# Cross-attention with residual, then a capacity-limited top-2 mixture of eight experts

A Trainium2 kernel in raw Bass, and a series of changes to it. Each change is traced through the code, then its result is given.

For each of 16 batches the kernel normalises `x`, attends over a 192-wide context, adds the residual, normalises again and routes every token to two of eight experts. PE, ACT, DVE and Pool all follow one list, `TIMELINE`, and semaphores order them against each other; most matmul results rotate through three work banks of PSUM. The normalised rows, with token number and gates, wait in `row`, and their destinations in `picki`, both rotating over three slots; Pool scatters them by indirect DMA into the HBM table, counting on `scatter0` to `scatter2`, 64 counts per batch. After all scatters an expert loop loads 640 rows per expert, applies the two layers with a Gelu between, weighs the result by the gate and adds it into `out_rows`. Products that need more precision than one float32r pass are built from high and low parts.

## The inputs

The reference program's inputs, by name, type and shape:

~~~text
x: float32 [16, 256, 256]
ctx_768: float32 [16, 256, 192]
L0_xattn_w_q: float32 [256, 1024]
L0_xattn_w_k: float32 [192, 1024]
L0_xattn_w_v: float32 [192, 1024]
L0_xattn_w_o: float32 [1024, 256]
L0_xattn_b_o: float32 [256]
L0_ffn_router_w: float32 [256, 8]
L0_ffn_router_b: float32 [8]
L0_ffn_w1: float32 [8, 256, 1024]
L0_ffn_b1: float32 [8, 1024]
L0_ffn_w2: float32 [8, 1024, 256]
L0_ffn_b2: float32 [8, 256]
~~~

## The kernel

This version passes the check below. Parts that the changes do not touch are left out, as marked.

~~~python
from contextlib import ExitStack
import concourse.bass as bass
from concourse import mybir
F32 = mybir.dt.float32
F32R = mybir.dt.float32r
BF16 = mybir.dt.bfloat16
I32 = mybir.dt.int32
ALU = mybir.AluOpType
ACT = mybir.ActivationFunctionType
AX = mybir.AxisListType
P = 128
B, S, D = 16, 256, 256
CD = 192
HD = 64
INNER = 1024
PAIRS = INNER // P
ST = S // P
DC = D // P
NE, HID = 8, 1024
HC = HID // P
N = B * S
CAP = -(-N * 5 // (NE * 4))
ET = CAP // P
EPS = 1e-5
SCALE = HD ** -0.5
BIG = 65536.0
ID, GATE = D, D + 1
ROW = D + 1 + NE
HALF = CAP // 2
PERIODS = B * PAIRS // 2
PER_B = PAIRS // 2
UNITS = 4
XRING = 4
TURNS = -(-ET // 2)
TURN_AFTER = (3, 5, 7)
WSPLITS = 4
SPLITS = [(0, 0, 256), (1, 0, 256), (0, 256, 512), (1, 256, 512), (0, 512, 1024), (1, 512, 1024)]
VSPLITS = [(2, 0, 512), (2, 512, 1024), (3, 0, 512), (3, 512, 1024)]
assert CAP == ET * P and CAP % 2 == 0 and HALF <= 512
def timeline():
    def steps(names, n):
        return [(name, n) for name in names.split()]
# ... lines 43 to 51 left out
    for m in range(1, PERIODS - 2):
        b, r = divmod(m, PER_B)
        out += steps("scores max0 max1 exp0 exp1", m)
        if r == 1 and 3 <= b:
            out += [("rank", b - 3)]
        if r == 1 and 2 <= b:
            out += [("x2add", ST * (b - 2) + 1)]
        out += [("split_lo", 5)] if m == 1 else []
        out += steps("max2 max3", m)
        out += steps(pv, m - 2) if m >= 2 else []
        if 3 <= b:
            out += {0: [("bias", b - 3)], 2: [("slot", b - 3)]}.get(r, [])
        if r == 1 and 2 <= b:
            out += steps("ln2_stats ln2_root", b - 2) + steps(q, m + 1) + steps(half[1], m - 1)
        else:
            out += steps(half[1], m - 1) + (steps("ln1_stats ln1_root", 1) if m == 1 else []) + steps(q, m + 1)
        if 3 <= b:
            out += {0: [("shift", b - 3)], 2: [("keys", b - 3)]}.get(r, [])
        out += steps("turn0 copy0", m - 1) + [("exp2", m)] + steps(k, m + 1) + steps(half[0], m)
        out += steps("turn1 copy1", m - 1) + steps("exp3 v", m)
        if r == 0 and b + 1 < B:
# ... lines 73 to 83 left out
            out += steps(xt, b + 1)
        if r == 2 and 2 <= b:
            out += steps("x2t x2t_sb", b - 2)
        if r == 2 and b + 2 < B:
            out += steps("ln1_stats ln1_root", b + 2)
        if r == 2 and 1 <= b:
            out += steps("o x2add", ST * (b - 1))
        if r == 0 and 2 <= b:
            out += [("o", ST * (b - 2) + 1)]
        if r == 3 and 2 <= b:
            out += [("logits", b - 2)]
        out += steps("turn3 copy3", m - 1)
        if r == 1 and 3 <= b:
            out += [("pos", b - 3)]
    c, d, e, m = B - 3, B - 2, B - 1, PERIODS - 2
    out += [*steps("scores max0 max1 exp0 exp1 max2 max3", m), *steps(pv, m - 2), ("slot", c - 1),
            *steps(half[1], m - 1), *steps(q, m + 1), ("keys", c - 1), *steps("turn0 copy0", m - 1), ("exp2", m),
            *steps(k, m + 1), *steps("x2t x2t_sb", c), *steps(half[0], m), *steps("turn1 copy1", m - 1),
            *steps("exp3 v", m), *steps("logits bias shift", c), *steps(half[1], m), *steps("turn2 copy2", m - 1),
            ("v_sb", m), *steps("o", ST * d), *steps("gate_exp gate", c), ("w_hi", 0), ("w_hi", 1),
            ("x2add", ST * d), ("rank", c), *steps("turn3 copy3", m - 1)]
    m += 1
    out += [("w_lo", 0), ("w_lo", 1), *steps("scores max0 max1 exp0 exp1 max2 max3", m), ("pv", m - 2), ("pos", c),
            ("a_hi", m - 2), *steps("turn0 copy0", m - 1), ("exp2", m), *steps("pick scatter", c - 1),
            ("a_lo", m - 2), *steps("turn1 copy1", m - 1), ("exp3", m), *steps(half[0], m),
            *steps("turn2 copy2", m - 1), *steps("turn3 copy3", m - 1), *steps("v v_sb", m), *steps("slot keys", c),
            *steps("turn0 copy0", m), *steps("turn1 copy1", m), *steps(half[1], m), ("o", ST * d + 1),
            ("pick", c), ("x2add", ST * d + 1), *steps("ln2_stats ln2_root", d), *steps(pv, m - 1),
            *steps("turn2 copy2", m), *steps("turn3 copy3", m), *steps(pv, m), ("ln2", d),
            ("w_hi", 2), ("w_hi", 3), *steps("o x2add", ST * e), *steps("o x2add", ST * e + 1),
            *steps("ln2_stats ln2_root", e), ("scatter", c), *steps("x2t x2t_sb logits", d), ("warm", 14),
            *steps("bias shift gate_exp gate", d), ("ln2", e), ("rank", d), *steps("x2t x2t_sb", e),
            *steps("pos slot keys", d), ("logits", e), ("warm", 18), *steps("bias shift gate_exp", e),
            *steps("pick scatter", d), *steps("gate rank pos slot keys pick scatter", e),
            ("w_lo", 2), ("w_lo", 3), ("warm", 90)]
    assert len(set(out)) == len(out)
    return out
def w_piece(w, cut):
    n = w.shape[1] // (WSPLITS // 2)
    return w[:, cut * n:(cut + 1) * n, :]
TIMELINE = timeline()
WORK_BANKS = 3
TURN_BANK = (4, 0, 1, 4)
WORKS = [(s, n) for s, n in TIMELINE if s in ("xt", "q", "k", "v", "pv", "o", "x2t", "logits", "pos")]
WORK_READ = {"xt": "xt_lo", "q": "q_lo", "k": "k_lo", "v": "v_sb", "pv": "a_lo", "o": "x2", "x2t": "x2t_sb",
             "logits": "biased", "pos": "slots"}
def build(nc, x, ctxt, wq, wk, wv, wo, bo, rw, rb, w1, b1, w2, b2, out):
    es = ExitStack()
    with es:
        sems = {}
        def sem(name):
            if name not in sems:
                sems[name] = es.enter_context(nc.semaphore("s_" + name))
            return sems[name]
        def sb(stack, name, shape, dt=F32):
            return stack.enter_context(nc.sbuf_tensor(name, [P, *shape], dt))
        psum = es.enter_context(nc.psum_tensor("psum", [P, 8, 512], F32))
        table = nc.dram_tensor("slot_table", [NE * CAP, ROW], F32, kind="Internal").ap()
# ... lines 142 to 161 left out
        probt = sb(rest, "probt", [2, UNITS, ST, S])
        early = ExitStack()
        sb(early, "before_wo", [PAIRS, S])
        wo_raw = sb(early, "wo_raw", [2, PAIRS // 2, D])
        sb(early, "before_blank", [PAIRS, S])
        blank = sb(early, "blank", [ET, ROW])
        early.close()
        ah, al = (sb(rest, n, [2, PAIRS, S], F32R) for n in ("ah", "al"))
        x2 = sb(rest, "x2", [2, ST, D])
        row = sb(rest, "row", [3, ST, ROW])
        x2t = sb(rest, "x2t", [DC, S])
        bo_all = sb(rest, "bo_all", [D])
        rwt = sb(rest, "rwt", [DC, NE])
        rb_all = sb(rest, "rb_all", [NE])
        upto = sb(rest, "upto", [P], BF16)
        ones = sb(rest, "ones", [P], BF16)
        lower = sb(rest, "lower", [NE, NE])
        slot0i = sb(rest, "slot0i", [NE], I32)
        slot0 = sb(rest, "slot0", [NE])
# ... lines 181 to 189 left out
        shifted, newton, power = (sb(rest, n, [ST]) for n in ("shifted", "newton", "power"))
        logit, lexp, gates = (sb(rest, n, [ST, NE]) for n in ("logit", "lexp", "gates"))
        lmax, lsum, linv = (sb(rest, n, [ST]) for n in ("lmax", "lsum", "linv"))
        above, equal = (sb(rest, n, [ST, NE, NE]) for n in ("above", "equal"))
        rank, slot, valid, lowkey, highkey = (sb(rest, n, [ST, NE])
                                              for n in ("rank", "slot", "valid", "lowkey", "highkey"))
        chosen = sb(rest, "chosen", [ST, NE], BF16)
        before = sb(rest, "before", [NE], BF16)
        pick, same = (sb(rest, n, [2, ST]) for n in ("pick", "same"))
        picki = sb(rest, "picki", [3, 2, ST], I32)
        rest.close()
        first.close()
        late = es.enter_context(ExitStack())
        w1r, w2r = sb(late, "w1r", [DC, HID]), sb(late, "w2r", [HC, D])
        w1h, w1l, w2h, w2l = [], [], [], []
        for r in range(2):
            w1h.append(sb(late, f"w1h{r}", [DC, HID], F32R))
            w1l.append(sb(late, f"w1l{r}", [DC, HID], F32R))
            w2h.append(sb(late, f"w2h{r}", [HC, D], F32R))
# ... lines 209 to 220 left out
        def piece(which, lo, hi, place):
            if which == 3:
                half, part = lo // 512, slice(lo // P, hi // P)
                return wo_raw[:, half, :, :], woh[:, part, :], wol[:, part, :]
            return (place.rearrange("p (k n) -> p k n", k=2), (wqh, wkh, wvh)[which][:, :, lo:hi],
                    (wql, wkl, wvl)[which][:, :, lo:hi])
        def pieces(at):
            return piece(*SPLITS[at], raw[at])
        def vpieces(at):
            return piece(*VSPLITS[at], vraw[at % 2])
        out_rows = out
        block = es.enter_context(nc.Block())
        def all_scattered(eng):
            for r in range(3):
                eng.wait_ge(sem(f"scatter{r}"), 16 * 2 * ST * ((B + 2 - r) // 3))
        def all_stored(eng):
            eng.wait_ge(sem("spare_clear"), 16)
            for r in range(2):
                eng.wait_ge(sem(f"x2_out{r}"), 16 * B // 2)
        def rows_ready(eng, e, u):
            if e == 0:
                eng.wait_ge(sem(f"rows_first{u}"), 16)
            else:
                eng.wait_ge(sem(f"rows_in{e % 2}"), 16 * ((e + 1) // 2))
        @block.sync
        def _(sp):
            def load_x(b):
                if b >= XRING:
                    sp.wait_ge(sem("x2"), ST * (b - XRING + 1))
                sp.dma_start(xin[:, b % XRING, :, :], x[b].rearrange("(t p) d -> p t d", p=P))\
                  .then_inc(sem(f"x_in{b % XRING}"), 16)
            def load_ctx(b):
                if b >= 2:
                    sp.wait_ge(sem("ctx"), b - 1)
                cols = slice(b * S, (b + 1) * S)
                sp.dma_start(c0[:, b % 2, :], ctxt[0:P, cols]).then_inc(sem(f"ctx_in{b % 2}"), 16)
                for h in range(2):
                    sp.dma_start(c1[h * HD:(h + 1) * HD, b % 2, :], ctxt[P:CD, cols])\
                      .then_inc(sem(f"ctx_in{b % 2}"), 16)
            def load_piece(which, lo, hi, dst, done):
# ... lines 261 to 265 left out
                else:
                    sp.dma_start(dst[:, 0, :], w[0:P, lo:hi]).then_inc(sem(done), 16)
                    for h in range(2):
                        sp.dma_start(dst[h * HD:(h + 1) * HD, 1, :], w[P:CD, lo:hi]).then_inc(sem(done), 16)
            def load_split(at):
                load_piece(*SPLITS[at], pieces(at)[0], f"w_in{at}")
            def load_vsplit(at):
                load_piece(*VSPLITS[at], vpieces(at)[0], f"v_in{at}")
# ... lines 274 to 289 left out
            sp.dma_start(rb_all[:, :], rb.partition_broadcast(P)).then_inc(sem("const_in"), 16)
            sp.dma_start(rwt[:, :, :], rw.rearrange("(k p) n -> p k n", p=P)).then_inc(sem("const_in"), 16)
            sp.dma_start(b1t[:, :, :], b1).then_inc(sem("b1_in"), 16)
            load_ctx(2)
# ... lines 294 to 299 left out
            def load_w(e):
                if e >= 1:
                    sp.wait_ge(sem("wsplit_hi"), WSPLITS * e)
                    sp.wait_ge(sem("wsplit_lo"), WSPLITS * e)
                sp.dma_start(w1r[:, :, :], w1[e].rearrange("(k p) n -> p k n", p=P)).then_inc(sem("w1_in"), 16)
                sp.dma_start(w2r[:, :, :], w2[e].rearrange("(k p) n -> p k n", p=P)).then_inc(sem("w2_in"), 16)
            def load_rows(e):
                if e == 0:
                    for u in range(TURNS):
                        s0, s1 = 2 * u, min(2 * u + 2, ET)
                        sp.dma_start(rows[:, 0, s0:s1, :],
                                     table[s0 * P:s1 * P, :].rearrange("(s p) w -> p s w", p=P))\
                          .then_inc(sem(f"rows_first{u}"), 16)
                    return
                if e >= 2:
                    sp.wait_ge(sem("y"), ET * (e - 1))
                sp.dma_start(rows[:, e % 2, :, :],
                             table[e * CAP:(e + 1) * CAP, :].rearrange("(s p) w -> p s w", p=P))\
                  .then_inc(sem(f"rows_in{e % 2}"), 16)
            for b in range(B):
                if b + 3 < B:
                    load_ctx(b + 3)
                sp.wait_ge(sem("x2"), ST * (b + 1))
                if b + XRING < B:
                    load_x(b + XRING)
                sp.dma_start(out_rows[b * S:(b + 1) * S, :].rearrange("(t p) d -> p t d", p=P),
                             x2[:, b % 2, :, :]).then_inc(sem(f"x2_out{b % 2}"), 16)
                if b == B - 3:
                    sp.wait_ge(sem("q"), PERIODS)
                    load_w(0)
            all_scattered(sp)
            all_stored(sp)
            load_rows(0)
            sp.dma_start(b2_all[:, :, :], b2.partition_broadcast(P)).then_inc(sem("b2_in"), 16)
            load_rows(1)
            load_w(1)
            load_rows(2)
            for e in range(2, NE):
                load_w(e)
                if e + 1 < NE:
# ... lines 340 to 342 left out
        def _(pool):
            done = [0]
            def link(ins):
                done[0] += 1
                ins.then_inc(sem("pool"), 1)
                pool.wait_ge(sem("pool"), done[0])
            def link_as(name, ins):
                ins.then_inc(sem(name), 1)
                told[name] = told.get(name, 0) + 1
                pool.wait_ge(sem(name), told[name])
# ... lines 353 to 355 left out
            link_as("ident", pool.affine_select(out=ident[:, :], in_=ident[:, :], compare_op=ALU.not_equal,
                                                fill=1.0, base=0, pattern=[[-1, P]], channel_multiplier=1))
            def ctx(b):
                p = b % 2
                pool.wait_ge(sem(f"ctx_in{p}"), 48 * (b // 2 + 1))
                if b >= 2:
                    pool.wait_ge(sem("k"), 4 * (b - 1))
                    pool.wait_ge(sem("v"), 4 * (b - 1))
                link(pool.tensor_copy(c1s[0:HD, p, :], c1[0:HD, p, :]))
                link(pool.tensor_copy(c1t[HD:P, :], c1[HD:P, p, :]))
                link(pool.tensor_copy(c0h[:, p, :], c0[:, p, :]))
                link(pool.tensor_tensor(c1s[HD:P, p, :], c1[HD:P, p, :], c1t[HD:P, :].bitcast(F32), ALU.subtract))
                link_as("ctx", pool.tensor_tensor(c0l[:, p, :], c0[:, p, :], c0h[:, p, :].bitcast(F32),
                                                  ALU.subtract))
            def inverse_root(which, n):
# ... lines 371 to 379 left out
                link_as(f"{which}_rstd", pool.tensor_tensor(root, root, newton[:, :], ALU.mult))
            def vsplit(w):
                pool.wait_ge(sem(f"v_in{w}"), 48 if VSPLITS[w][0] == 2 else 16)
                whole, head, rest_ = vpieces(w)
                link(pool.tensor_copy(head, whole))
                pool.tensor_tensor(rest_, whole, head.bitcast(F32), ALU.subtract).then_inc(sem("vsplit"), 1)
            def split_w(piece):
                part, cut = divmod(piece, WSPLITS // 2)
                pool.wait_ge(sem("wsplit_hi"), piece + 1)
                pool.tensor_tensor(w_piece((w1l, w2l)[part][0], cut), w_piece((w1r, w2r)[part], cut),
                                   w_piece((w1h, w2h)[part][0], cut).bitcast(F32), ALU.subtract)\
                    .then_inc(sem("wsplit_lo"), 1)
            def residual(b):
                pool.wait_ge(sem("const_in"), 48)
                pool.wait_ge(sem("ln1"), b + 1)
                for t in range(ST):
                    link_as("residual", pool.tensor_tensor(xin[:, b % XRING, t, :], xin[:, b % XRING, t, :],
                                                           bo_all[:, :], ALU.add))
            def constants():
                link(pool.memset(upto[:, :], 1.0))
                link(pool.affine_select(out=upto[:, :], in_=upto[:, :], compare_op=ALU.is_ge, fill=0.0, base=0,
# ... lines 401 to 411 left out
                link(pool.memset(blank[:, :, :], 0.0))
                link_as("blank", pool.tensor_copy(blank[:, :, ID], dumpi[:, :]))
            def slots(b):
                if b == 0:
                    pool.wait_ge(sem("table_clear"), 16 * NE)
                pool.wait_ge(sem("picks"), b + 1)
                for k in range(2):
                    for t in range(ST):
                        pool.indirect_dma_start(
                            out=table, out_offset=bass.IndirectOffsetOnAxis(ap=picki[:, b % 3, k, t:t + 1], axis=0),
                            in_=row[:, b % 3, t, :], in_offset=None, bounds_check=NE * CAP - 1,
                            oob_is_err=False).then_inc(sem(f"scatter{b % 3}"), 16)
            moving = []
            for stage, n in TIMELINE:
                if moving and stage in ("ctx", "ln1_root", "ln2_root", "vsplit", "constants", "residual", "w_lo"):
                    for b in moving:
                        pool.wait_ge(sem(f"scatter{b % 3}"), 16 * 2 * ST * (b // 3 + 1))
                    moving.clear()
                if stage == "scatter":
                    moving.append(n)
                if stage == "ctx":
                    ctx(n)
                if stage in ("ln1_root", "ln2_root"):
                    inverse_root(stage[:3], n)
                if stage == "vsplit":
                    vsplit(n)
                if stage == "constants":
                    constants()
                if stage == "residual":
# ... lines 441 to 446 left out
            for e in range(NE):
# ... lines 448 to 450 left out
                for s in range(ET):
                    pool.wait_ge(sem("y"), ET * e + s + 1)
                    pool.indirect_dma_start(
                        out=out_rows, out_offset=bass.IndirectOffsetOnAxis(ap=rowi[:, e % 2, s:s + 1], axis=0),
                        in_=y[:, e % 2, s, :], in_offset=None, bounds_check=N + CAP - 1, oob_is_err=True,
                        compute_op=ALU.add).then_inc(sem("added"), 16)
        @block.tensor
        def _(pe):
            work = {w: n for n, w in enumerate(WORKS)}
            def bank(stage, n):
                at = work[stage, n]
                if at >= WORK_BANKS:
                    s, m = WORKS[at - WORK_BANKS]
                    pe.wait_ge(sem(WORK_READ[s]), m + 1)
                return psum[:, 5 + at % WORK_BANKS, :]
            def products(dst, terms):
                for j, (lhs, rhs) in enumerate(terms):
                    mm = pe.matmul(dst, lhs, rhs, start=(j == 0), stop=(j == len(terms) - 1))
                return mm
            def warm(at):
                for j in range(at):
                    pe.transpose(psum[:, 4, j % 4 * P:(j % 4 + 1) * P], ident[:, :], ident[:, :])
            def xt(b):
                dst = bank("xt", b)
                pe.wait_ge(sem("ln1"), b + 1)
                for k in range(DC):
                    for t in range(ST):
                        mm = pe.transpose(dst[:, k * S + t * P:k * S + (t + 1) * P],
                                          xn[:, t, k * P:(k + 1) * P], ident[:, :])
                mm.then_inc(sem("xt"), 1)
# ... lines 481 to 531 left out
            def turn(m, u):
# ... lines 533 to 539 left out
                for qb in range(ST):
                    for kb in range(ST):
                        mm = pe.transpose(psum[:, TURN_BANK[u], kb * S + qb * P:kb * S + (qb + 1) * P],
                                          prob[:, m % 2, u, qb, kb * P:(kb + 1) * P], ident[:, :])
                mm.then_inc(sem("turn"), 1)
            def pv(m):
                b, c = divmod(2 * m, PAIRS)
                dst = bank("pv", m)
                pe.wait_ge(sem("v_sb"), 4 * b + (2 if c < PAIRS // 2 else 4))
                pe.wait_ge(sem("probt"), UNITS * (m + 1))
                for cc in range(2):
                    for kb in range(ST):
                        for h in range(2):
                            cols = slice((2 * (c + cc) + h) * HD, (2 * (c + cc) + h + 1) * HD)
                            mm = pe.matmul(dst[h * HD:(h + 1) * HD, cc * S:(cc + 1) * S], v[:, b % 2, kb, cols],
                                           probt[:, m % 2, 2 * cc + h, kb, :], start=(kb == 0), stop=(kb == ST - 1))
                mm.then_inc(sem("pv"), 1)
            def o(n):
                b, t = divmod(n, ST)
                dst, tt = bank("o", n), slice(t * P, (t + 1) * P)
                pe.wait_ge(sem("a_lo"), PER_B * (b + 1) - 1)
                if n == 0:
                    pe.wait_ge(sem("vsplit"), 4)
                for c in range(PAIRS):
                    if c == PAIRS - 2:
                        pe.wait_ge(sem("a_lo"), PER_B * (b + 1))
                    for j, (a, w) in enumerate(((ah, woh), (ah, wol), (al, woh))):
                        mm = pe.matmul(dst[:, 0:D], a[:, b % 2, c, tt], w[:, c, :], start=(c == 0 and j == 0),
                                       stop=(c == PAIRS - 1 and j == 2))
                mm.then_inc(sem("o"), 1)
            def x2t_(b):
                dst = bank("x2t", b)
                pe.wait_ge(sem("ln2"), b + 1)
                for k in range(DC):
                    for t in range(ST):
                        mm = pe.transpose(dst[:, k * S + t * P:k * S + (t + 1) * P],
                                          row[:, b % 3, t, k * P:(k + 1) * P], ident[:, :])
                mm.then_inc(sem("x2t"), 1)
            def logits(b):
                dst = bank("logits", b)
                pe.wait_ge(sem("x2t_sb"), b + 1)
                for t in range(ST):
                    mm = products(dst[:, t * NE:(t + 1) * NE],
                                  [(x2t[:, k, t * P:(t + 1) * P], rwt[:, k, :]) for k in range(DC)])
                mm.then_inc(sem("logits"), 1)
            def pos(b):
                dst = bank("pos", b)
                pe.wait_ge(sem("chosen"), b + 1)
                products(dst[:, 0:NE], [(upto[:, :], chosen[:, 0, :]), (ones[:, :], before[:, :])])
                products(dst[:, NE:2 * NE], [(upto[:, :], chosen[:, 1, :]), (ones[:, :], chosen[:, 0, :]),
                                             (ones[:, :], before[:, :])]).then_inc(sem("pos"), 1)
            pe.wait_ge(sem("ident"), 1)
            steps = dict(warm=warm, xt=xt, q=q, k=k, v=v_, scores=scores, pv=pv, o=o, x2t=x2t_, logits=logits, pos=pos,
                         turn0=lambda m: turn(m, 0), turn1=lambda m: turn(m, 1), turn2=lambda m: turn(m, 2),
# ... lines 594 to 597 left out
            def turn_rows(e, u):
# ... lines 599 to 602 left out
                for s in range(2 * u, min(2 * u + 2, ET)):
                    for kk in range(DC):
                        col = (s - 2 * u) * D + kk * P
                        mm = pe.transpose(psum[:, 6 + at % 2, col:col + P],
                                          rows[:, e % 2, s, kk * P:(kk + 1) * P], ident[:, :])
                mm.then_inc(sem("turn_rows"), 1)
            def up(e):
                r = e % 2
                pe.wait_ge(sem("buf_lo"), TURNS * (e + 1) - (e == 0))
                pe.wait_ge(sem("wsplit_lo"), WSPLITS * e + WSPLITS // 2)
                for j in range(HC):
# ... lines 614 to 617 left out
                    for half in range(2):
# ... lines 619 to 621 left out
                        mm = products(psum[:, 2 * (at % 2) + half, 0:HALF],
                                      [(w[:, kk, cols], a[:, r, kk, hs]) for kk in range(DC)
                                       for w, a in ((w1h[r], bufh), (w1h[r], bufl), (w1l[r], bufh))])
                    mm.then_inc(sem("up"), 1)
                    if e + 1 < NE and j in TURN_AFTER:
                        turn_rows(e + 1, TURN_AFTER.index(j))
# ... lines 628 to 650 left out
        def _(act):
            copy = lambda dst, src, **kw: act.activation(dst, src, ACT.Copy, **kw)
            def work_bank(stage, n):
                return psum[:, 5 + WORKS.index((stage, n)) % WORK_BANKS, :]
            def split(w):
                act.wait_ge(sem(f"w_in{w}"), 48 if SPLITS[w][0] in (1, 2) else 16)
                whole, head, _ = pieces(w)
                copy(head, whole).then_inc(sem("split_hi"), 1)
            def xt(b):
                act.wait_ge(sem("xt"), b + 1)
                if b >= 2:
                    act.wait_ge(sem("q"), 4 * (b - 1))
                copy(xth[:, b % 2, :, :], work_bank("xt", b).rearrange("p (k s) -> p k s", k=DC))\
                    .then_inc(sem("xt_hi"), 1)
            def q(n):
                act.wait_ge(sem("q"), n + 1)
                if n >= 2:
                    act.wait_ge(sem("scores"), 4 * (n - 1))
                copy(qh[:, n % 2, :, :], work_bank("q", n).rearrange("p (c s) -> p c s", c=2), scale=SCALE)\
                    .then_inc(sem("q_hi"), 1)
            def k(n):
                act.wait_ge(sem("k"), n + 1)
                if n >= 2:
                    act.wait_ge(sem("scores"), 4 * (n - 1))
                copy(kh[:, n % 2, :, :], work_bank("k", n).rearrange("p (c s) -> p c s", c=2))\
                    .then_inc(sem("k_hi"), 1)
# ... lines 677 to 686 left out
            def exps(m, u):
                act.wait_ge(sem("max"), UNITS * m + u + 1)
                if m == 1 and u == 0:
                    act.wait_ge(sem("vsplit"), 1)
                if m >= 2:
                    act.wait_ge(sem("turn"), UNITS * (m - 2) + u + 1)
# ... lines 693 to 697 left out
            def turn(m, u):
# ... lines 699 to 701 left out
                if m >= 2:
                    act.wait_ge(sem("pv"), m - 1)
                copy(probt[:, m % 2, u, :, :], psum[:, TURN_BANK[u], :].rearrange("p (k s) -> p k s", k=ST))\
                    .then_inc(sem("probt"), 1)
            def pv(m):
                b, c = divmod(2 * m, PAIRS)
                act.wait_ge(sem("pv"), m + 1)
                if m == PER_B:
                    act.wait_ge(sem("vsplit"), 4)
                if b >= 2:
                    act.wait_ge(sem("o"), ST * (b - 1))
                copy(ah[:, b % 2, c:c + 2, :], work_bank("pv", m).rearrange("p (c s) -> p c s", c=2))\
                    .then_inc(sem("a_hi"), 1)
            def x2t_(b):
                act.wait_ge(sem("x2t"), b + 1)
                if b >= 1:
                    act.wait_ge(sem("logits"), b)
                copy(x2t[:, :, :], work_bank("x2t", b).rearrange("p (k s) -> p k s", k=DC))\
                    .then_inc(sem("x2t_sb"), 1)
            def gate(b):
                act.wait_ge(sem("shifted"), b + 1)
                act.activation(lexp[:, :, :], logit[:, :, :], ACT.Exp).then_inc(sem("gate_exp"), 1)
            def split_w(e, piece):
                r, part, cut = e % 2, *divmod(piece, WSPLITS // 2)
                if e == 0:
                    act.wait_ge(sem(("k", "v")[part]), (PERIODS, 4 * B)[part])
                act.wait_ge(sem(("w1_in", "w2_in")[part]), 16 * (e + 1))
                if e >= 2:
                    act.wait_ge(sem("down"), ET * (e - 1))
                if e == 1 and piece == 0:
                    act.wait_ge(sem("slots"), B)
                    all_scattered(act)
                    all_stored(act)
                copy(w_piece((w1h, w2h)[part][r], cut), w_piece((w1r, w2r)[part], cut))\
                    .then_inc(sem("wsplit_hi"), 1)
            steps = dict(split_hi=split, xt_hi=xt, q_hi=q, k_hi=k, v_sb=v_, a_hi=pv, x2t_sb=x2t_, gate_exp=gate,
                         w_hi=lambda piece: split_w(0, piece),
                         exp0=lambda m: exps(m, 0), exp1=lambda m: exps(m, 1), exp2=lambda m: exps(m, 2),
                         exp3=lambda m: exps(m, 3), copy0=lambda m: turn(m, 0), copy1=lambda m: turn(m, 1),
                         copy2=lambda m: turn(m, 2), copy3=lambda m: turn(m, 3))
            for stage, n in TIMELINE:
# ... lines 743 to 757 left out
            for e in range(NE):
                for j in range(HC):
# ... lines 760 to 763 left out
                    act.activation(hid[:, at % 2, :].rearrange("p (a s) -> p a s", a=2),
                                   psum[:, 2 * (at % 2):2 * (at % 2) + 2, 0:HALF], ACT.Gelu,
                                   bias=b1t[:, e, j:j + 1]).then_inc(sem("gelu"), 1)
                    if e + 1 < NE and j in TURN_AFTER:
                        turn_rows(e + 1, TURN_AFTER.index(j))
# ... lines 769 to 772 left out
        def _(dve):
            done = [0]
            def link(ins):
                done[0] += 1
                ins.then_inc(sem("dve"), 1)
                dve.wait_ge(sem("dve"), done[0])
            def work_bank(stage, n):
                return psum[:, 5 + WORKS.index((stage, n)) % WORK_BANKS, :]
            def rest_of(dst, whole, head):
                return dve.tensor_tensor(dst, whole, head.bitcast(F32), ALU.subtract)
            def ln_stats(which, n, src):
                if n >= 1:
                    dve.wait_ge(sem(f"{which}_rstd"), n)
                for t in range(ST):
                    last = dve.bn_stats(stats[:, t, :], src(t))
                link(last)
                for t in range(ST):
                    last = dve.bn_aggr(mean_var[which][:, t, :], stats[:, t, :])
                last.then_inc(sem(f"{which}_var"), 1)
            def ln_apply(which, n, src, dst):
                dve.wait_ge(sem(f"{which}_rstd"), n + 1)
                for t in range(ST):
                    last = dve.tensor_scalar(dst(t), src(t), mean_var[which][:, t, 0:1], rstd[which][:, t:t + 1],
                                             ALU.subtract, ALU.mult)
                last.then_inc(sem(which), 1)
            def split(w):
                dve.wait_ge(sem("split_hi"), w + 1)
                whole, head, rest_ = pieces(w)
                rest_of(rest_, whole, head).then_inc(sem("split_lo"), 1)
            def ln1_stats(b):
                dve.wait_ge(sem(f"x_in{b % XRING}"), 16 * (b // XRING + 1))
                ln_stats("ln1", b, lambda t: xin[:, b % XRING, t, :])
            def ln1(b):
                if b >= 1:
                    dve.wait_ge(sem("xt"), b)
                ln_apply("ln1", b, lambda t: xin[:, b % XRING, t, :], lambda t: xn[:, t, :])
            def xt(b):
                dve.wait_ge(sem("xt_hi"), b + 1)
                rest_of(xtl[:, b % 2, :, :], work_bank("xt", b).rearrange("p (k s) -> p k s", k=DC),
                        xth[:, b % 2, :, :]).then_inc(sem("xt_lo"), 1)
            def q(n):
                dve.wait_ge(sem("q_hi"), n + 1)
                dve.scalar_tensor_tensor(ql[:, n % 2, :, :], work_bank("q", n).rearrange("p (c s) -> p c s", c=2),
                                         SCALE, qh[:, n % 2, :, :].bitcast(F32), ALU.mult, ALU.subtract)\
                   .then_inc(sem("q_lo"), 1)
            def k(n):
                dve.wait_ge(sem("k_hi"), n + 1)
                rest_of(kl[:, n % 2, :, :], work_bank("k", n).rearrange("p (c s) -> p c s", c=2),
                        kh[:, n % 2, :, :]).then_inc(sem("k_lo"), 1)
            def maxima(m, u):
                dve.wait_ge(sem("scores"), UNITS * m + u + 1)
                dve.tensor_reduce(negmax[:, m % 2, u, :], psum[:, u, :].rearrange("p (q s) -> p q s", q=ST),
                                  AX.X, ALU.max, negate=True).then_inc(sem("max"), 1)
            def inverse(m, half):
                dve.wait_ge(sem("exp"), UNITS * m + 2 * (half + 1))
                dve.reciprocal(invtot[:, m % 2, 2 * half:2 * half + 2, :], total[:, m % 2, 2 * half:2 * half + 2, :])\
                   .then_inc(sem("inv"), 1)
            def norm(m, u):
                dve.wait_ge(sem("inv"), 2 * m + u // 2 + 1)
                for qb in range(ST):
                    last = dve.tensor_scalar(prob[:, m % 2, u, qb, :], prob[:, m % 2, u, qb, :],
                                             invtot[:, m % 2, u, qb:qb + 1], None, ALU.mult)
                last.then_inc(sem("norm"), 1)
            def pv(m):
                b, c = divmod(2 * m, PAIRS)
                dve.wait_ge(sem("a_hi"), m + 1)
                if m == PER_B:
                    dve.wait_ge(sem("table_clear"), 16 * NE)
                    dve.wait_ge(sem("spare_clear"), 16)
                rest_of(al[:, b % 2, c:c + 2, :], work_bank("pv", m).rearrange("p (c s) -> p c s", c=2),
                        ah[:, b % 2, c:c + 2, :]).then_inc(sem("a_lo"), 1)
            def o(n):
                b, t = divmod(n, ST)
                dve.wait_ge(sem("o"), n + 1)
                if t == 0:
                    dve.wait_ge(sem("residual"), ST * (b + 1))
                    if b >= 2:
                        dve.wait_ge(sem(f"x2_out{b % 2}"), 16 * (b // 2))
                dve.tensor_tensor(x2[:, b % 2, t, :], work_bank("o", n)[:, 0:D], xin[:, b % XRING, t, :], ALU.add)\
                   .then_inc(sem("x2"), 1)
            def ln2_stats(b):
                dve.wait_ge(sem("x2"), ST * (b + 1))
                ln_stats("ln2", b, lambda t: x2[:, b % 2, t, :])
            def ln2(b):
                if b >= 3:
                    dve.wait_ge(sem(f"scatter{b % 3}"), 16 * 2 * ST * (b // 3))
                ln_apply("ln2", b, lambda t: x2[:, b % 2, t, :], lambda t: row[:, b % 3, t, 0:D])
            def bias(b):
                dve.wait_ge(sem("logits"), b + 1)
                if b == 0:
                    dve.wait_ge(sem("const_in"), 48)
                dve.tensor_tensor(logit[:, :, :], work_bank("logits", b)[:, 0:ST * NE]
                                  .rearrange("p (t e) -> p t e", t=ST),
                                  rb_all[:, :].unsqueeze(1).to_broadcast([P, ST, NE]), ALU.add)\
                   .then_inc(sem("biased"), 1)
            def shift(b):
                dve.wait_ge(sem("biased"), b + 1)
                link(dve.tensor_reduce(lmax[:, :], logit[:, :, :], AX.X, ALU.max))
                dve.tensor_tensor(logit[:, :, :], logit[:, :, :], lmax[:, :].unsqueeze(2).to_broadcast([P, ST, NE]),
                                  ALU.subtract).then_inc(sem("shifted"), 1)
# ... lines 873 to 885 left out
            def rank_(b):
# ... lines 887 to 891 left out
                link(dve.tensor_reduce(rank[:, :, :], above[:, :, :, :], AX.X, ALU.add))
                dve.tensor_scalar(chosen[:, :, :], rank[:, :, :], 2.0, None, ALU.is_lt).then_inc(sem("chosen"), 1)
            def slot_(b):
                dve.wait_ge(sem("pos"), b + 1)
                count = work_bank("pos", b)[:, 0:ST * NE].rearrange("p (t e) -> p t e", t=ST)
                dve.tensor_tensor(slot[:, :, :], count, slot0[:, :].unsqueeze(1).to_broadcast([P, ST, NE]), ALU.add)
                dve.scalar_tensor_tensor(valid[:, :, :], count, float(CAP), chosen[:, :, :], ALU.is_le, ALU.mult)\
                   .then_inc(sem("slots"), 1)
            def keys(b):
                dve.wait_ge(sem("slots"), b + 1)
                for t in range(ST if b + 1 < B else 0):
                    link(dve.tensor_tensor(before[:, :], before[:, :], chosen[:, t, :], ALU.add))
                dve.tensor_tensor(row[:, b % 3, :, GATE:ROW], gates[:, :, :], valid[:, :, :], ALU.mult)
                dve.tensor_scalar(row[:, b % 3, :, ID], tok[:, :], float(b * S), None, ALU.add)
                dve.scalar_tensor_tensor(lowkey[:, :, :], slot[:, :, :], -BIG, valid[:, :, :], ALU.add, ALU.mult)
                dve.scalar_tensor_tensor(highkey[:, :, :], slot[:, :, :], 1.0, valid[:, :, :], ALU.add, ALU.mult)\
                   .then_inc(sem("keys"), 1)
            def pick_(b):
                dve.wait_ge(sem("keys"), b + 1)
                if b >= 3:
                    dve.wait_ge(sem(f"scatter{b % 3}"), 16 * 2 * ST * (b // 3))
                dve.tensor_reduce(pick[:, 0, :], lowkey[:, :, :], AX.X, ALU.min)
                link(dve.tensor_reduce(pick[:, 1, :], highkey[:, :, :], AX.X, ALU.max))
                dve.tensor_scalar(pick[:, 0, :], pick[:, 0, :], BIG, None, ALU.add)
                link(dve.tensor_scalar(pick[:, 1, :], pick[:, 1, :], -1.0, None, ALU.add))
                link(dve.tensor_tensor(same[:, 0, :], pick[:, 1, :], pick[:, 0, :], ALU.is_le))
                link(dve.scalar_tensor_tensor(pick[:, 1, :], same[:, 0, :], BIG, pick[:, 1, :], ALU.mult, ALU.add))
                dve.tensor_copy(picki[:, b % 3, :, :], pick[:, :, :]).then_inc(sem("picks"), 1)
            def split_w(e, piece):
                r, part, cut = e % 2, *divmod(piece, WSPLITS // 2)
                dve.wait_ge(sem("wsplit_hi"), WSPLITS * e + piece + 1)
                rest_of(w_piece((w1l, w2l)[part][r], cut), w_piece((w1r, w2r)[part], cut),
                        w_piece((w1h, w2h)[part][r], cut)).then_inc(sem("wsplit_lo"), 1)
            steps = dict(split_lo=split, ln1=ln1, xt_lo=xt, q_lo=q, k_lo=k, max0=lambda m: maxima(m, 0), max1=lambda m: maxima(m, 1),
                         max2=lambda m: maxima(m, 2), max3=lambda m: maxima(m, 3), a_lo=pv, x2add=o,
                         inv0=lambda m: inverse(m, 0), inv1=lambda m: inverse(m, 1),
                         norm0=lambda m: norm(m, 0), norm1=lambda m: norm(m, 1), norm2=lambda m: norm(m, 2),
# ... lines 929 to 941 left out
            def row_numbers(e):
                for u in range(TURNS):
                    rows_ready(dve, e, u)
                if e >= 2:
                    dve.wait_ge(sem("added"), 16 * ET * (e - 1))
                dve.tensor_copy(rowi[:, e % 2, :], rows[:, e % 2, :, ID]).then_inc(sem("rowi"), 1)
            def split_hid(at):
                j = at % HC
# ... lines 950 to 955 left out
            def weigh(e, s):
                dve.wait_ge(sem("down"), ET * e + s + 1)
                if e >= 2 and s == 0:
                    dve.wait_ge(sem("added"), 16 * ET * (e - 1))
                link(dve.tensor_tensor(y[:, e % 2, s, :], psum[:, 4 + (ET * e + s) % 2, 0:D], b2_all[:, e, :], ALU.add))
                dve.tensor_scalar(y[:, e % 2, s, :], y[:, e % 2, s, :], rows[:, e % 2, s, GATE + e:GATE + e + 1],
                                  None, ALU.mult).then_inc(sem("y"), 1)
            for u in range(TURNS):
                turn_rows(0, u)
# ... lines 965 to 976 left out
def kernel(x, ctx_768, L0_xattn_w_q, L0_xattn_w_k, L0_xattn_w_v, L0_xattn_w_o, L0_xattn_b_o,
# ... lines 978 to 991 left out
    for name, a in ins.items():
        a = np.ascontiguousarray(a)
        arrays[f"in_{name}"] = a
        args.append(nc.dram_tensor(f"in_{name}", a.shape, F32, kind="ExternalInput").ap())
    args.append(nc.dram_tensor("out_rows", (N + CAP, D), F32, kind="ExternalOutput").ap())
# ... lines 997 to 1000 left out
~~~

## The check

Each version is built for the chip and then run in the instruction-level simulator with its race detector on. The run must end, and the outputs must be finite and agree with the reference within bounds. A version can fail by a data race (a PSUM bank conflict among them), a semaphore race, a deadlock, NaN or inf, wrong values, a read of memory that it has not written, or a refusal by the build. The simulator fills memory that was never written with NaN and refuses most reads of bytes that still belong to an earlier tile.

## Change 1, to the kernel above

~~~diff
--- before.py
+++ after.py
@@ -108,10 +108,10 @@
             ("a_lo", m - 2), *steps("turn1 copy1", m - 1), ("exp3", m), *steps(half[0], m),
             *steps("turn2 copy2", m - 1), *steps("turn3 copy3", m - 1), *steps("v v_sb", m), *steps("slot keys", c),
             *steps("turn0 copy0", m), *steps("turn1 copy1", m), *steps(half[1], m), ("o", ST * d + 1),
-            ("pick", c), ("x2add", ST * d + 1), *steps("ln2_stats ln2_root", d), *steps(pv, m - 1),
-            *steps("turn2 copy2", m), *steps("turn3 copy3", m), *steps(pv, m), ("ln2", d),
+            ("pick", c), ("x2add", ST * d + 1), *steps("ln2_stats ln2_root", d), ("scatter", c), *steps("pv a_hi a_lo", m - 1),
+            *steps("turn2 copy2", m), *steps("turn3 copy3", m), ("ln2", d), *steps("pv a_hi a_lo", m),
             ("w_hi", 2), ("w_hi", 3), *steps("o x2add", ST * e), *steps("o x2add", ST * e + 1),
-            *steps("ln2_stats ln2_root", e), ("scatter", c), *steps("x2t x2t_sb logits", d), ("warm", 14),
+            *steps("ln2_stats ln2_root", e), *steps("x2t x2t_sb logits", d), ("warm", 14),
             *steps("bias shift gate_exp gate", d), ("ln2", e), ("rank", d), *steps("x2t x2t_sb", e),
             *steps("pos slot keys", d), ("logits", e), ("warm", 18), *steps("bias shift gate_exp", e),
             *steps("pick scatter", d), *steps("gate rank pos slot keys pick scatter", e),
@@ -424,8 +424,8 @@
             moving = []
             for stage, n in TIMELINE:
                 if moving and stage in ("ctx", "ln1_root", "ln2_root", "vsplit", "constants", "residual", "w_lo"):
-                    for b in moving:
-                        pool.wait_ge(sem(f"scatter{b % 3}"), 16 * 2 * ST * (b // 3 + 1))
+                    b = moving.pop()
+                    pool.wait_ge(sem(f"scatter{b % 3}"), 16 * 2 * ST * (b // 3 + 1))
                     moving.clear()
                 if stage == "scatter":
                     moving.append(n)
~~~

The change issues the scatter of batch `c` earlier, puts `ln2` of `d` before the last `pv`, and has Pool wait only for the newest batch in `moving`. Two things are to be checked: whether any batch dropped from `moving` without a wait is covered before its `row`, `picki` or `table` is reused, and whether the new step order leaves every engine's wait satisfiable by earlier steps.

A batch makes `2 * ST` = 4 scatters, 64 counts. In the tail Pool appends 12 and meets `ln2_root` of 14, appends 13 and meets `ln2_root` of 15, then appends 14 and 15 before `w_lo` 2. There `moving.pop()` takes 15 and drops 14. Slot 2 of `row` and `picki` is not taken again after batch 14. For batches 0 to 12, `ln2` and `pick_` of `b + 3` themselves wait for `scatter{b % 3}` at 64 times `b // 3 + 1`. `table` is read behind `all_scattered(sp)`, which asks 384, 320 and 320, batch 14 included in the last.

Scatter 13 asks `picks` at 14, and `("pick", c)` stands earlier. `ln2` of 14 asks `ln2_rstd` at 15, posted by the `ln2_root` that Pool runs before scatter 13. It also asks `scatter2` at 256, the counts of batches 2, 5, 8 and 11, all issued before batch 12.

Neither step needs `pv` of 63, and neither `scatter` nor `ln2` is in `WORKS`, so the work banks keep their order. Each wait points at an earlier step.

Verdict: it passes the check.

Result: the version passed the check.

## Change 2, to the kernel above

~~~diff
--- before.py
+++ after.py
@@ -59,8 +59,12 @@
         out += [("split_lo", 5)] if m == 1 else []
         out += steps("max2 max3", m)
         out += steps(pv, m - 2) if m >= 2 else []
+        if r == 3 and 2 <= b:
+            out += [("logits", b - 2)]
         if 3 <= b:
-            out += {0: [("bias", b - 3)], 2: [("slot", b - 3)]}.get(r, [])
+            out += {2: [("slot", b - 3)]}.get(r, [])
+        if r == 3 and 2 <= b:
+            out += [("bias", b - 2)]
         if r == 1 and 2 <= b:
             out += steps("ln2_stats ln2_root", b - 2) + steps(q, m + 1) + steps(half[1], m - 1)
         else:
@@ -90,8 +94,6 @@
             out += steps("o x2add", ST * (b - 1))
         if r == 0 and 2 <= b:
             out += [("o", ST * (b - 2) + 1)]
-        if r == 3 and 2 <= b:
-            out += [("logits", b - 2)]
         out += steps("turn3 copy3", m - 1)
         if r == 1 and 3 <= b:
             out += [("pos", b - 3)]
@@ -579,8 +581,11 @@
                 dst = bank("logits", b)
                 pe.wait_ge(sem("x2t_sb"), b + 1)
                 for t in range(ST):
-                    mm = products(dst[:, t * NE:(t + 1) * NE],
-                                  [(x2t[:, k, t * P:(t + 1) * P], rwt[:, k, :]) for k in range(DC)])
+                    for k in range(DC):
+                        for h in range(2):
+                            r = slice(h * HD, (h + 1) * HD)
+                            mm = pe.matmul(dst[r, t * NE:(t + 1) * NE], x2t[:, k, t * P + h * HD:t * P + (h + 1) * HD],
+                                           rwt[:, k, :], start=(k == 0), stop=(k == DC - 1))
                 mm.then_inc(sem("logits"), 1)
             def pos(b):
                 dst = bank("pos", b)
~~~

The change moves `logits` and `bias` earlier in the loop and splits each `logits` product into two matmuls writing 64 output partitions each. Two things are to be checked: whether the `start` flags of the interleaved halves leave each other's partial sums intact, and whether the new `WORKS` order lets every work bank be read before reuse without engines waiting in a circle.

Half `h` writes partitions 0 to 63 or 64 to 127, that is quadrants 0 and 1 or quadrants 2 and 3. The Trainium skill's PSUM page says that a starting matmul clears written-bits in its bank only on the quadrants it writes, and clears no data. For one `t` the order is `k` 0 for both halves, then `k` 1 for both, so each half starts once and adds once. The start of `t` = 1 clears bits over columns 0 to 7, whose sums are already complete.

At `r == 3` the works run `x2t` and `o` from the end of the previous period, then `pv` of `m - 2`, then `logits`. Its bank was that of `x2t`, read under `x2t_sb`, which `logits` awaits anyway.

The next works are `q`, `k` and `v`, which wait for `x2`, `a_lo` and `biased`. DVE ran that `x2add` in the previous period, and runs `a_lo` and then `bias` before `q_lo`. `bias` waits for `logits`, issued by PE before `q`. Every wait points backwards in `TIMELINE`, so no circle closes.

Verdict: it passes the check.

Result: the version passed the check.

## Change 3, to the kernel above

~~~diff
--- before.py
+++ after.py
@@ -901,8 +901,8 @@
                 dve.wait_ge(sem("slots"), b + 1)
                 for t in range(ST if b + 1 < B else 0):
                     link(dve.tensor_tensor(before[:, :], before[:, :], chosen[:, t, :], ALU.add))
-                dve.tensor_tensor(row[:, b % 3, :, GATE:ROW], gates[:, :, :], valid[:, :, :], ALU.mult)
-                dve.tensor_scalar(row[:, b % 3, :, ID], tok[:, :], float(b * S), None, ALU.add)
+                dve.tensor_tensor(row[:, b % 2, :, GATE:ROW], gates[:, :, :], valid[:, :, :], ALU.mult)
+                dve.tensor_scalar(row[:, b % 2, :, ID], tok[:, :], float(b * S), None, ALU.add)
                 dve.scalar_tensor_tensor(lowkey[:, :, :], slot[:, :, :], -BIG, valid[:, :, :], ALU.add, ALU.mult)
                 dve.scalar_tensor_tensor(highkey[:, :, :], slot[:, :, :], 1.0, valid[:, :, :], ALU.add, ALU.mult)\
                    .then_inc(sem("keys"), 1)
~~~

The change makes `keys` write the `GATE` and `ID` columns of `row` at slot `b % 2`, while `ln2`, `x2t_` and `slots` keep `b % 3`. Two things are to be checked: whether each row that `slots` scatters carries the gates and token number of its own batch, and whether `keys` writes a slot only after scatters reading those columns have finished.

`slots` sends `row[:, b % 3, t, :]`, all 265 columns, since `ROW` is `D + 1 + NE`. Columns 0 to 255 come from `ln2` at slot `b % 3`. Columns 256 to 264, the token number and eight gates, come from `keys`, now at slot 0 or 1. Batches 0 and 1 still agree. For batch 2 `keys` writes slot 0, while the scatter released by `picks` at 3 reads slot 2, whose last nine columns have received nothing. That scatter reads unwritten bytes of `row`; on a chip the table would take stale gates and token numbers. Batch 3 would follow with a second kind of error, sending from slot 0 what `keys` of 2 put there.

Apart from its `link` waits, `keys` waits only for `slots`. Its columns were guarded by `ln2` of the same batch, which awaits `scatter{b % 3}` and so the batch three back. Under `b % 2` the columns overwritten belong to batch `b - 2`, which that wait does not name. This mismatch is not what decides: even with batch 0's scatter finished, slot 2 is incomplete when batch 2 is sent.

Verdict: it reads memory that it has not written, or goes out of bounds.

Result: the version read memory that it had not written, or went out of bounds.

~~~text
RuntimeError: Attempt to read data for sbuf tensor row (id: 40) accessed memory that's partially uninitialized
~~~

## Change 4, to the kernel above

~~~diff
--- before.py
+++ after.py
@@ -196,7 +196,7 @@
         chosen = sb(rest, "chosen", [ST, NE], BF16)
         before = sb(rest, "before", [NE], BF16)
         pick, same = (sb(rest, n, [2, ST]) for n in ("pick", "same"))
-        picki = sb(rest, "picki", [3, 2, ST], I32)
+        picki = sb(rest, "picki", [2, 2, ST], I32)
         rest.close()
         first.close()
         late = es.enter_context(ExitStack())
@@ -230,9 +230,6 @@
             return piece(*VSPLITS[at], vraw[at % 2])
         out_rows = out
         block = es.enter_context(nc.Block())
-        def all_scattered(eng):
-            for r in range(3):
-                eng.wait_ge(sem(f"scatter{r}"), 16 * 2 * ST * ((B + 2 - r) // 3))
         def all_stored(eng):
             eng.wait_ge(sem("spare_clear"), 16)
             for r in range(2):
@@ -327,7 +324,7 @@
                 if b == B - 3:
                     sp.wait_ge(sem("q"), PERIODS)
                     load_w(0)
-            all_scattered(sp)
+            sp.wait_ge(sem("scatter"), 16 * 2 * ST * B)
             all_stored(sp)
             load_rows(0)
             sp.dma_start(b2_all[:, :, :], b2.partition_broadcast(P)).then_inc(sem("b2_in"), 16)
@@ -418,17 +415,12 @@
                 for k in range(2):
                     for t in range(ST):
                         pool.indirect_dma_start(
-                            out=table, out_offset=bass.IndirectOffsetOnAxis(ap=picki[:, b % 3, k, t:t + 1], axis=0),
-                            in_=row[:, b % 3, t, :], in_offset=None, bounds_check=NE * CAP - 1,
-                            oob_is_err=False).then_inc(sem(f"scatter{b % 3}"), 16)
-            moving = []
+                            out=table, out_offset=bass.IndirectOffsetOnAxis(ap=picki[:, b % 2, k, t:t + 1], axis=0),
+                            in_=row[:, b % 2, t, :], in_offset=None, bounds_check=NE * CAP - 1,
+                            oob_is_err=False).then_inc(sem("scatter"), 16)
+                if b < B - 4:
+                    pool.wait_ge(sem("scatter"), 16 * 2 * ST * (b + 1))
             for stage, n in TIMELINE:
-                if moving and stage in ("ctx", "ln1_root", "ln2_root", "vsplit", "constants", "residual", "w_lo"):
-                    for b in moving:
-                        pool.wait_ge(sem(f"scatter{b % 3}"), 16 * 2 * ST * (b // 3 + 1))
-                    moving.clear()
-                if stage == "scatter":
-                    moving.append(n)
                 if stage == "ctx":
                     ctx(n)
                 if stage in ("ln1_root", "ln2_root"):
@@ -573,7 +565,7 @@
                 for k in range(DC):
                     for t in range(ST):
                         mm = pe.transpose(dst[:, k * S + t * P:k * S + (t + 1) * P],
-                                          row[:, b % 3, t, k * P:(k + 1) * P], ident[:, :])
+                                          row[:, b % 2, t, k * P:(k + 1) * P], ident[:, :])
                 mm.then_inc(sem("x2t"), 1)
             def logits(b):
                 dst = bank("logits", b)
@@ -730,7 +722,7 @@
                     act.wait_ge(sem("down"), ET * (e - 1))
                 if e == 1 and piece == 0:
                     act.wait_ge(sem("slots"), B)
-                    all_scattered(act)
+                    act.wait_ge(sem("scatter"), 16 * 2 * ST * B)
                     all_stored(act)
                 copy(w_piece((w1h, w2h)[part][r], cut), w_piece((w1r, w2r)[part], cut))\
                     .then_inc(sem("wsplit_hi"), 1)
@@ -854,9 +846,9 @@
                 dve.wait_ge(sem("x2"), ST * (b + 1))
                 ln_stats("ln2", b, lambda t: x2[:, b % 2, t, :])
             def ln2(b):
-                if b >= 3:
-                    dve.wait_ge(sem(f"scatter{b % 3}"), 16 * 2 * ST * (b // 3))
-                ln_apply("ln2", b, lambda t: x2[:, b % 2, t, :], lambda t: row[:, b % 3, t, 0:D])
+                if b >= 2:
+                    dve.wait_ge(sem("scatter"), 16 * 2 * ST * (b - 1))
+                ln_apply("ln2", b, lambda t: x2[:, b % 2, t, :], lambda t: row[:, b % 2, t, 0:D])
             def bias(b):
                 dve.wait_ge(sem("logits"), b + 1)
                 if b == 0:
@@ -901,22 +893,22 @@
                 dve.wait_ge(sem("slots"), b + 1)
                 for t in range(ST if b + 1 < B else 0):
                     link(dve.tensor_tensor(before[:, :], before[:, :], chosen[:, t, :], ALU.add))
-                dve.tensor_tensor(row[:, b % 3, :, GATE:ROW], gates[:, :, :], valid[:, :, :], ALU.mult)
-                dve.tensor_scalar(row[:, b % 3, :, ID], tok[:, :], float(b * S), None, ALU.add)
+                dve.tensor_tensor(row[:, b % 2, :, GATE:ROW], gates[:, :, :], valid[:, :, :], ALU.mult)
+                dve.tensor_scalar(row[:, b % 2, :, ID], tok[:, :], float(b * S), None, ALU.add)
                 dve.scalar_tensor_tensor(lowkey[:, :, :], slot[:, :, :], -BIG, valid[:, :, :], ALU.add, ALU.mult)
                 dve.scalar_tensor_tensor(highkey[:, :, :], slot[:, :, :], 1.0, valid[:, :, :], ALU.add, ALU.mult)\
                    .then_inc(sem("keys"), 1)
             def pick_(b):
                 dve.wait_ge(sem("keys"), b + 1)
-                if b >= 3:
-                    dve.wait_ge(sem(f"scatter{b % 3}"), 16 * 2 * ST * (b // 3))
+                if b >= 2:
+                    dve.wait_ge(sem("scatter"), 16 * 2 * ST * (b - 1))
                 dve.tensor_reduce(pick[:, 0, :], lowkey[:, :, :], AX.X, ALU.min)
                 link(dve.tensor_reduce(pick[:, 1, :], highkey[:, :, :], AX.X, ALU.max))
                 dve.tensor_scalar(pick[:, 0, :], pick[:, 0, :], BIG, None, ALU.add)
                 link(dve.tensor_scalar(pick[:, 1, :], pick[:, 1, :], -1.0, None, ALU.add))
                 link(dve.tensor_tensor(same[:, 0, :], pick[:, 1, :], pick[:, 0, :], ALU.is_le))
                 link(dve.scalar_tensor_tensor(pick[:, 1, :], same[:, 0, :], BIG, pick[:, 1, :], ALU.mult, ALU.add))
-                dve.tensor_copy(picki[:, b % 3, :, :], pick[:, :, :]).then_inc(sem("picks"), 1)
+                dve.tensor_copy(picki[:, b % 2, :, :], pick[:, :, :]).then_inc(sem("picks"), 1)
             def split_w(e, piece):
                 r, part, cut = e % 2, *divmod(piece, WSPLITS // 2)
                 dve.wait_ge(sem("wsplit_hi"), WSPLITS * e + piece + 1)
~~~

The change indexes `row` and `picki` by `b % 2` and counts all scatters on one `scatter` semaphore, on which Pool waits while `b < B - 4`. Two things are to be checked: whether no later batch's increments can satisfy the waits in `ln2` and `pick_` early, and whether the scatters of `b - 2` can be issued before DVE stops at those waits.

Each batch adds 64 counts. For batches 0 to 11 Pool waits inside `slots` for 64 * (b + 1), so no later scatter is issued before that batch is complete. This settles every threshold up to 768, hence `ln2` and `pick_` through batch 13. `ln2` of 14 asks 832, which is batch 12. The next counts come from 13, and Pool reaches `("scatter", c)` only after `ln2_root` of 15. That step works on the variance DVE's `ln2_stats` of 15 hands over with `ln2_var`, behind `ln2` of 14. `ln2` of 15 asks 896, and batch 14 needs `pick_` of 14, which is later on DVE. The `pick_` waits of 14 and 15 repeat 832 and 896, already met.

In the loop `keys` of a batch comes three periods before `ln2_stats` of the batch two later, and batch 12 shows `scatter` one period behind `keys`. In the tail scatter 12 stands before `ln2_root` of 14. Scatter 13 stands before `ln2` of 15 and needs only `pick` of 13 and `ln2_stats` of 15, both earlier on DVE. Pool's new wait is for its own DMAs, so no circle closes.

Verdict: it passes the check.

Result: the version passed the check.

## Change 5, on top of change 1

~~~diff
--- before.py
+++ after.py
@@ -424,8 +424,8 @@
             moving = []
             for stage, n in TIMELINE:
                 if moving and stage in ("ctx", "ln1_root", "ln2_root", "vsplit", "constants", "residual", "w_lo"):
-                    b = moving.pop()
-                    pool.wait_ge(sem(f"scatter{b % 3}"), 16 * 2 * ST * (b // 3 + 1))
+                    for b in moving:
+                        pool.wait_ge(sem(f"scatter{b % 3}"), 16 * 2 * ST * (b // 3 + 1))
                     moving.clear()
                 if stage == "scatter":
                     moving.append(n)
~~~

The change makes Pool wait for every batch listed in `moving`, rather than only the last, before clearing the list. Two things are to be checked: whether the count awaited on each `scatter{b % 3}` is reached by scatters that Pool has already issued, and whether holding Pool there, notably before `w_lo`, leaves no other engine waiting on Pool work that those scatters need.

`moving` receives a batch at its `scatter` step, and the batches up to `b` on one semaphore number `b // 3 + 1`, each worth 64 counts. At `ln2_root` of 14 the list is [12], asking `scatter0` for 320, from batches 0, 3, 6, 9 and 12. At `ln2_root` of 15 it is [13], asking `scatter1` for 320, from 1, 4, 7, 10 and 13. Before `w_lo` 2 it is [14, 15], asking `scatter2` for 320, from 2, 5, 8, 11 and 14, and `scatter0` for 384, which adds 15. Pool has issued every one of these scatters before it reaches the wait. Only the wait for 14 is new against the version it starts from.

Those scatters read `row` and `picki`, which DVE finished before raising `picks`, so once issued they need no step of another engine. `w_lo` 2 and 3 come later than the wait, and the SP and ACT waits on `wsplit_lo` or the scatter counts stay open meanwhile. Pool, however, waits for DMAs alone, so it passes and those waits are then served. No circle closes.

Verdict: it passes the check.

Result: the version passed the check.
